# A change to a kernel

A Trainium2 kernel in raw Bass. Each change is traced through the code before it is run; then its result is given, and at the end why.

## The inputs

From the reference program:

~~~python
kernel_name = 'mk_xattn_seq_d4_seqx_r8_6295c4'
~~~

The reference program's inputs, by name, type and shape:

~~~text
x: float32 [4, 256, 512]
ctx_4096: float32 [4, 64, 512]
fside_BxSxS_0: float32 [4, 256, 256]
mask_BxS2_ik0: int32 [4, 64]
L0_xattn_lora_B: float32 [8, 512, 64]
L0_xattn_router_W: float32 [8, 512]
L0_xattn_router_b: float32 [8]
L1_xattn_Wq: float32 [512, 512]
L1_xattn_bq: float32 [512]
L1_xattn_Wk: float32 [512, 512]
L1_xattn_bk: float32 [512]
L1_xattn_Wv: float32 [512, 512]
L1_xattn_bv: float32 [512]
L1_xattn_Wo: float32 [512, 512]
L1_xattn_bo: float32 [512]
L1_xattn_ln_g: float32 [512]
L1_xattn_ln_b: float32 [512]
~~~

## The kernel

This version passes the check below. Parts that the changes do not touch are left out, as marked.

~~~python
from contextlib import ExitStack
import concourse.bass as bass
from concourse import mybir
ALU = mybir.AluOpType
ACT = mybir.ActivationFunctionType
F32 = mybir.dt.float32
F32R = mybir.dt.float32r
BF16 = mybir.dt.bfloat16
I32 = mybir.dt.int32
U32 = mybir.dt.uint32
AX_X = mybir.AxisListType.X
P = 128
B, S, H = 4, 256, 512
V = 64
NH, HD = 32, 16
NE, R = 8, 64
KC = H // P
ST = S // P
HC = P // HD
NBLK, LAYERS = 4, 2
UNITS = NBLK * LAYERS
TOPK = 8
SLOPE = 0.01
LORA_SCALE = 32.0 / R
QK_SCALE = HD ** -0.5
MASKED = -1e30
TAKEN = -2.0 ** 127
TAKEN_SCALE = -2.0 ** -119
TAKEN_BIAS = -255.0
NAN_LIMIT = 1e4
LN_EPS = 1e-5
PART = 2 * HD
STACKED = 3 * PART + 4
BANKS = 8
BANK = 512
WARM_UP = 5
POOL_LN = ()
LOADS = "xyz0 ctxT x0 loraB wk xyz1 x1 small wq wv wo"
PE_STEPS = """
mb0:0 dist0_0:7 dist0_1:5 lora0:6 dist0_2:2 dist0_3:4 router0:0 keys:6,7 lora1:2 mixed0:0,1 router1:2 values:4,5
mixed1:2,0 dist1_0:7 adjT0:4,5 ua0:3,6 ub0 uc0 dist1_1:4 dist1_2:5 ua1:1,2 qa0:7,3 qb0 dist1_3:6 ub1 sc0_0:4,5 qc0
uc1 sc0_1:0,1 lora2:6 adjT1:2,3 router2:0 dist2_0:1 sc0_2:4,5 sc0_3:6,7 qa1:3,2 dist2_1:7 qb1 dist2_2:4 shift0:5
dist2_3:1 lora3:6 mixed2:0,3 router3:5 sc1_0:6,7 qc1 ua2:0,4 w0_0:2,3 sc1_1:6,7 ub2 sc1_2:2,3 w0_1:6,7 uc2 w0_2:2,3
w0_3:6,7 at0_0:0,1,5 at0_1 at0_2 at0_3 sc1_3:6,7 qa2:3,2 qb2 shift1:0 mixed3:6,7 norm0:4,5 qc2 sc2_0:0,1 rows0:5,4
oa0 sc2_1:0,1 ob0 w1_0:2,3 oc0 sc2_2:6,7 w1_1:0,1 ua3:5,2 sc2_3:6,7 ub3 uc3 w1_2:6,7 shift2:5 at1_0:0,1,3 at1_1
w1_3:4,5 at1_2 at1_3 rows1:7,4 qa3:2,6 qb3 norm1:0,1 qc3 wa0_0:2,3,0 wb0_0 sc3_0:0,1 wc0_0 wd0_0 oa1 sc3_1:0,1
sc3_2:2,3 ob1 w2_0:0,1 oc1 w2_1:2,3 sc3_3:0,1 ga0_0:7,6 gb0_0 w2_2:2,3 at2_0:0,1,5 at2_1 gc0_0 gd0_0 w2_3:2,3
shift3:7 at2_2 at2_3 rows2:2,7 wa1_0:4,6,1 wb1_0 wc1_0 wd1_0 norm2:0,1 wa0_1:5,3,0 wb0_1 wc0_1 oa2 wd0_1 ob2 oc2
ga1_0:6,0 gb1_0 w3_0:4,5 gc1_0 gd1_0 w3_1:4,5 ga0_1:1,2 gb0_1 gc0_1 w3_2:6,7 at3_0:4,5,3 at3_1 dist3_0:0 w3_3:6,7
gd0_1 at3_2 at3_3 wa1_1:1,6,1 wb1_1 wc1_1 adjT2:4,5 dist3_1:7 wd1_1 wa0_2:3,2,0 wb0_2 wc0_2 norm3:0,1 wd0_2 ga1_1:7,6
gb1_1 gc1_1 gd1_1 ga0_2:2,0 gb0_2 gc0_2 gd0_2 wa2_0:6,1,1 wa1_2:7,3,0 wb1_2 wb2_0 wc1_2 wd1_2 wc2_0 rows3:0,2 oa3 ob3
oc3 ga1_2:6,7 gb1_2 gc1_2 gd1_2 wd2_0 wa0_3:0,4,0 wb0_3 wc0_3 wd0_3 ga2_0:7,5 gb2_0 gc2_0 gd2_0 dist3_2:2 dist3_3:3
wa1_3:6,1,1 wb1_3 wc1_3 ga0_3:5,4 wd1_3 gb0_3 gc0_3 gd0_3 adjT3:2,3 wa3_0:1,7,0 wb3_0 wc3_0 ga1_3:2,5 gb1_3 wd3_0
gc1_3 gd1_3 ga3_0:3,4 gb3_0 gc3_0 wa0_4:0,6,0 gd3_0 wb0_4 wc0_4 wd0_4 wa2_1:3,4,1 wb2_1 wc2_1 wd2_1 ga0_4:7,5 gb0_4
wa3_1:1,3,0 gc0_4 gd0_4 ga2_1:6,2 gb2_1 gc2_1 gd2_1 wb3_1 wc3_1 wd3_1 wa1_4:0,4,1 wb1_4 wc1_4 ga3_1:3,1 gb3_1 wd1_4
gc3_1 gd3_1 wa2_2:5,2,0 wb2_2 wc2_2 wd2_2 ga1_4:1,3 gb1_4 gc1_4 gd1_4 wa3_2:7,6,1 wb3_2 wc3_2 wd3_2 ga2_2:4,0 gb2_2
gc2_2 gd2_2 ga3_2:7,2 gb3_2 gc3_2 gd3_2 wa1_5:4,6,1 wb1_5 wc1_5 wd1_5 wa2_3:0,2,0 wb2_3 wc2_3 ga1_5:3,6 wd2_3 gb1_5
gc1_5 gd1_5 ga2_3:1,0 gb2_3 gc2_3 wa3_3:4,2,1 wb3_3 wc3_3 wd3_3 gd2_3 wa1_6:7,1,0 wb1_6 wc1_6 wd1_6 ga3_3:5,6 gb3_3
gc3_3 gd3_3 wa2_4:0,2,1 wb2_4 wc2_4 wd2_4 ga1_6:1,4 gb1_6 wa3_4:7,5,0 wb3_4 ga2_4:2,3 gc1_6 gd1_6 wc3_4 wd3_4 gb2_4
gc2_4 gd2_4 ga3_4:4,6 gb3_4 gc3_4 gd3_4 wa0_5:0,3,1 wb0_5 wc0_5 wd0_5 wa2_5:2,4,0 wb2_5 wc2_5 ga0_5:1,7 wd2_5 gb0_5
gc0_5 gd0_5 wa3_5:3,5,1 wb3_5 wc3_5 wd3_5 ga2_5:0,7 gb2_5 gc2_5 gd2_5 wa0_6:5,4,0 wb0_6 wc0_6 wd0_6 ga3_5:6,2 gb3_5
gc3_5 gd3_5 wa2_6:3,1,1 wb2_6 wc2_6 wd2_6 ga0_6:2,0 gb0_6 gc0_6 gd0_6 wa3_6:6,4,0 wb3_6 wc3_6 wd3_6 ga2_6:7,5 gb2_6
gc2_6 gd2_6 ga3_6:1,0 wa0_7:3,4,0 wb0_7 wc0_7 wd0_7 gb3_6 gc3_6 gd3_6 wa2_7:5,7,1 wb2_7 wc2_7 wd2_7 ga0_7:2,0 gb0_7
gc0_7 ga2_7:3,4 gb2_7 gc2_7 gd2_7 wa3_7:5,6,1 wb3_7 wc3_7 wd3_7 wa1_7:2,3,0 wb1_7 wc1_7 wd1_7 ga3_7:1,5 gb3_7 gd0_7
gc3_7 gd3_7 ga1_7:3,7 gb1_7 gc1_7 gd1_7
"""
ACT_STEPS = """
sq0 low0 rE0 lbh wqh low1 mh0_0 rE1 mh0_1 kh kb0 sq1 woh mh1_0 adjC0 xh0_0 mh1_1 xh0_1 sq2 qh0_0 xb0_0 qf0_0 qh0_1
xb0_1 qf0_1 xh1_0 low2 adjC1 xh1_1 rE2 kb1 qh1_0 sh0 qf1_0 xb1_1 low3 mh2_0 mh2_1 vb0 qh1_1 qf1_1 rE3 xb1_0 ex0_0
ex0_1 ex0_2 ex0_3 xh2_0 xh2_1 kb2 ac0_0 ac0_1 qh2_0 sh1 ah0_0 qh2_1 ah0_1 xb2_0 qf2_0 mh3_1 qf2_1 xb2_1 mh3_0 vb1
ex1_0 dev0 ex1_1 kb3 sh2 ex1_2 xh3_0 ex1_3 xh3_1 fh ph0_0 ac1_1 ac1_0 vb2 qf3_0 qh3_0 ph0_1 qf3_1 ah1_0 qh3_1 xb3_0
uh0_0 uh0_1 ah1_1 ex2_0 ex2_1 dev1 sq3 ex2_2 ph1_1 ex2_3 sh3 ph1_0 xb3_1 ph0_3 ph0_2 ac2_1 ac2_0 uh1_1 ah2_0 vb3
uh0_2 ah2_1 uh1_0 uh0_3 ex3_0 dev2 ex3_1 ex3_2 ph1_3 ph1_2 ph0_4 ex3_3 ac3_0 ac3_1 ph0_5 uh1_2 uh1_3 uh0_4 ph2_0
ah3_0 uh0_5 ph2_1 ah3_1 ph1_4 ph1_5 uh1_5 ph0_6 uh1_4 uh2_0 adjC2 ph0_7 uh2_1 dev3 ph1_7 uh0_7 ph1_6 uh0_6 uh1_7
ph3_0 uh1_6 ph3_1 adjC3 uh3_0 ph2_2 ph0_9 uh3_1 ph0_8 ph2_3 uh0_8 ph3_2 uh0_9 uh2_2 ph1_8 ph3_3 uh2_3 ph1_9 uh3_3
uh3_2 ph2_4 uh1_9 uh1_8 ph2_5 uh2_5 ph3_5 ph3_4 ph1_10 uh2_4 uh3_4 uh3_5 ph1_11 ph2_6 ph0_10 ph2_7 ph0_11 uh1_11
uh1_10 uh2_7 uh2_6 ph3_7 ph3_6 ph1_12 ph1_13 uh3_6 ph2_8 uh3_7 uh1_12 uh1_13 ph2_9 ph3_8 uh2_8 ph3_9 uh2_9 uh3_8
uh3_9 ph2_11 ph2_10 ph1_15 uh0_10 uh0_11 ph3_10 ph3_11 uh2_10 uh2_11 ph0_12 ph0_13 uh3_10 uh3_11 ph2_13 uh0_12 uh0_13
ph2_12 uh2_13 ph3_13 uh2_12 ph3_12 ph0_15 uh3_12 ph0_14 uh3_13 ph2_15 ph2_14 ph1_14 uh0_14 uh0_15 uh2_14 ph3_15
uh2_15 ph3_14 uh3_14 uh3_15 uh1_15 uh1_14
"""
DVE_STEPS = """
mr fa a_ready fm init near0_0 rA0 near0_1 near0_3 near0_2 rB0 rA1 mk ml0_0 rB1 kl vr ml0_1 near1_0 ml1_0 raw0_0
nan0_0 raw0_1 xl0_0 nan0_1 ml1_1 xl0_1 near1_1 near1_2 near1_3 raw1_0 mx0_0 nan1_0 raw1_1 mx0_1 xl1_0 nan1_1 rA2
mx0_3 xl1_1 mx0_2 near2_0 rB2 near2_1 sl0 near2_2 ml2_0 mx1_0 ml2_1 rA3 near2_3 rB3 mx1_1 raw2_0 mx1_2 nan2_0 raw2_1
nan2_1 xl2_0 xl2_1 mx1_3 rc0 sl1 dv0_0 dv0_1 al0_0 al0_1 mx2_0 ml3_1 mx2_1 ml3_0 st0_0 ce0_0 st0_1 mx2_2 ce0_1 ln0
mx2_3 raw3_0 nan3_0 sl2 raw3_1 nan3_1 xl3_0 lk0_0:0 xl3_1 rc1 fl lk0_1:2 dv1_1 dv1_0 al1_0 mx3_0 ul0_0 ul0_1 al1_1
mx3_1 mx3_2 st1_0 ce1_0 st1_1 mx3_3 ce1_1 ln1 lk1_1:1 lk1_0:0 pt0_0 lk0_2:3 pt0_1 lk0_3:2 sl3 rc2 dv2_0 dv2_1 al2_0
al2_1 ul1_0 ul0_2 ul1_1 st2_0 st2_1 ce2_0 pt1_0 ul0_3 lk1_2:1 ce2_1 ln2 pt0_2 pt1_1 lk1_3:0 lk0_4:2 pt0_3 lk0_5:3
# ... lines 90 to 102 left out
POOL_STEPS = """
# ... lines 104 to 109 left out
SP_STEPS = """
kst ld_xyz2 ks0 ld_x2 qsh0 qs0 ld_x3 sd0 qsh1 qs1 ks1 sd1 ld_fs qsh2 qs2 sd2 ks2 ld_xyz3 qsh3 sd3 ks3 qs3
"""
def steps_of(text):
    steps = []
    for word in text.split():
        name, _, where = word.partition(":")
        kind = name.rstrip("0123456789_")
        b, _, i = name[len(kind):].partition("_")
        steps.append((kind, int(b or 0), int(i or 0), tuple(int(k) for k in where.split(",") if k)))
    return steps
def xattn_graph_kernel(nc, xT, ctx, ctxT, mask, maskT, fsideT, lora_BT, router_WT, router_b,
                       WqT, bq_cols, WkT, bk_cols, WvT, bv, WoT, bo, ln_g, ln_b, out):
    pe_steps, act_steps, dve_steps, pool_steps, sp_steps = [
        steps_of(text) for text in (PE_STEPS, ACT_STEPS, DVE_STEPS, POOL_STEPS, SP_STEPS)]
    nth, steps_by_kind = {}, {}
    for steps in (pe_steps, act_steps, dve_steps, pool_steps, sp_steps):
        for kind, b, i, _ in steps:
            of_kind = steps_by_kind.setdefault(kind, [])
            nth[kind, b, i] = len(of_kind)
            of_kind.append((b, i))
    banks_of, p_buf, p_holder, u_buf, u_holder, read_before, holder = {}, {}, {}, {}, {}, {}, {}
    for kind, b, i, where in pe_steps:
        if kind == "wa":
            where, (u,) = where[:2], where[2:]
            u_buf[b, i], u_holder[b, i] = u, holder.get(("u", u))
            holder["u", u] = (b, i)
        if where:
            banks_of[kind, b, i] = where
            read_before[kind, b, i] = list(dict.fromkeys(holder[k] for k in where if k in holder))
        for part, k in enumerate(where):
            holder[k] = (kind, b, i, 0 if kind in ("keys", "values", "adjT", "sc", "w") else part)
    for kind, b, i, where in dve_steps:
        if kind == "lk":
# ... lines 144 to 146 left out
    with stack:
        def sb(name, shape, dt=F32, where=stack):
            return where.enter_context(nc.sbuf_tensor(name, shape, dt))
        def sem(name):
            return stack.enter_context(nc.semaphore(name))
        def under(*tensors):
            with ExitStack() as early:
                return [sb(name, shape, dt, early) for name, shape, dt in tensors]
        points = sb("points", [P, B, ST, H])
        adj = sb("adj", [P, B, KC, H], F32R)
        ident = sb("ident", [P, P])
        ident_h = sb("ident_h", [P, P], BF16)
# ... lines 159 to 203 left out
        half_col = sb("half_col", [P, 2])
        top8 = sb("top8", [P, KC, TOPK])
        bq_col = sb("bq_col", [P, KC])
        bk_col = sb("bk_col", [P, KC])
# ... lines 208 to 210 left out
        mask_col = sb("mask_col", [P, B])
        a_router = points[:, 3].rearrange("p t h -> p (t h)")[:, 0:KC * (R + NE)]\
            .rearrange("p (k n) -> p k n", k=KC)
        bv_all = points[:, 2, 0]
        xyz = [xyz_0[:], points[:, 1, 0], xyz_0[:], xyz_0[:]]
        xyz_n = [xyz_n0[:], points[:, 1, 1], xyz_n0[:], xyz_n0[:]]
        att_hi = adj[:, 2, 0:2].rearrange("p m (t s) -> p (m t) s", s=S)
        wo_hi = adj[:, 3]
        x_bo = [points[:, b].rearrange("p t h -> p (t h)").rearrange("p (c s) -> p c s", c=KC) for b in range(B)]
        front = ExitStack()
        def fb(name, shape, dt=F32):
            return sb(name, shape, dt, front)
        loraB_hi = fb("loraB_hi", [P, KC, H], F32R)
        loraB_raw, = under(("loraB_raw", [P, KC, H], F32))
# ... lines 225 to 248 left out
        for b in (0, 1):
            p_hi[b] = sb(f"p_hi{b}", [P, ST * H], F32R)
            p_lo[b] = sb(f"p_lo{b}", [P, ST * H], F32R)
        u_hi = sb("u_hi", [P, 2, KC, S], F32R)
        u_lo = sb("u_lo", [P, 2, KC, S], F32R)
        p_hi[2] = sb("p_hi2", [P, ST * H], F32R)
        p_lo[2] = sb("p_lo2", [P, ST * H], F32R)
        p_hi[3], p_lo[3] = p_hi3, p_lo3
        psum = [stack.enter_context(nc.psum_tensor(f"slot{k}", [P, 2 * BANK], F32)) for k in range(BANKS // 2)]
# ... lines 258 to 292 left out
        logits_ready = sem("logits_ready")
        mix_ready = sem("mix_ready")
        mixT_lo_ready = sem("mixT_lo_ready")
        raw_ready = sem("raw_ready")
        x1_ready = sem("x1_ready")
        x1_lo_ready = sem("x1_lo_ready")
        ctx_filled = sem("ctx_filled")
        k_lo_ready = sem("k_lo_ready")
        v_ready = sem("v_ready")
        near_ready = sem("near_ready")
        max_ready = sem("max_ready")
        shift_lo = sem("shift_lo")
        inv_ready = sem("inv_ready")
        att_ready = sem("att_ready")
        att_lo_ready = sem("att_lo_ready")
        var_ready = sem("var_ready")
        scale_ready = sem("scale_ready")
        centered = sem("centered")
        ln_dve = sem("ln_dve")
        fs_lo_ready = sem("fs_lo_ready")
        p_full_ready = sem("p_full_ready")
        u_lo_ready = sem("u_lo_ready")
        points_ready = sem("points_ready")
        sq_ready = sem("sq_ready")
        low_ready = sem("low_ready")
        lge_ready = sem("lge_ready")
        mixT_hi_ready = sem("mixT_hi_ready")
        x1_hi_ready = sem("x1_hi_ready")
        x_bo_ready = sem("x_bo_ready")
        q_ready = sem("q_ready")
        q_hi_ready = sem("q_hi_ready")
        k_hi_ready = sem("k_hi_ready")
        loraB_hi_ready = sem("loraB_hi_ready")
        wq_hi_ready = sem("wq_hi_ready")
        adj_copied = sem("adj_copied")
        shift_hi = sem("shift_hi")
        v_blk_ready = sem("v_blk_ready")
        prob_ready = sem("prob_ready")
        att_read = sem("att_read")
        att_hi_ready = sem("att_hi_ready")
        wo_hi_ready = sem("wo_hi_ready")
        dev_ready = sem("dev_ready")
        normed = sem("normed")
        fs_hi_ready = sem("fs_hi_ready")
        p_hi_ready = sem("p_hi_ready")
        u_hi_ready = sem("u_hi_ready")
        pool_step = sem("pool_step")
        idents = sem("idents")
        blk_consts = sem("blk_consts")
        k_stack_zero = sem("k_stack_zero")
        k_blk_zero = sem("k_blk_zero")
        rows_set = sem("rows_set")
        loraB_lo_ready = sem("loraB_lo_ready")
        wq_lo_ready = sem("wq_lo_ready")
        wo_lo_ready = sem("wo_lo_ready")
        k_blk_ready = sem("k_blk_ready")
        diag_ready = sem("diag_ready")
        half_ready = sem("half_ready")
        q_lo_ready = sem("q_lo_ready")
        adj_ready = sem("adj_ready")
        ln_pool = sem("ln_pool")
        p_lo_ready = sem("p_lo_ready")
        k_stored = sem("k_stored")
        k_stacked = sem("k_stacked")
        q_hi_stacked = sem("q_hi_stacked")
        q_lo_stacked = sem("q_lo_stacked")
        shift_stacked = sem("shift_stacked")
        stored = sem("stored")
        def after(eng, signal, kind, b=0, i=0, each=1):
            eng.wait_ge(signal, each * (nth[kind, b, i] + 1))
        def loaded(eng, name, count=1):
            eng.wait_ge(loads[name], 16 * count)
        def wait_ln(eng, b):
            if b in POOL_LN:
                after(eng, ln_pool, "pln", b)
            else:
                after(eng, ln_dve, "ln", b)
        def chain(eng, step):
            count = [0]
            def link(ins):
                count[0] += 1
                ins.then_inc(step, 1)
                eng.wait_ge(step, count[0])
            return link
        def flat(x, pattern="p c n -> p (c n)"):
            return x[:].rearrange(pattern)
        def half_of(x, i):
            return x[:, 2 * i:2 * i + 2].rearrange("p c n -> p (c n)")
        def unit(kind, n):
            return steps_by_kind[kind][n]
        def bank(kind, b, i=0, part=0):
            k = banks_of[kind, b, i][part]
            return psum[k // 2][:, (k % 2) * BANK:(k % 2 + 1) * BANK]
        def both_banks(kind, b, i=0):
            return psum[banks_of[kind, b, i][0] // 2]
        k_bounce = [nc.dram_tensor(f"k_{part}_bounce", (KC, P, B, V), F32, kind="Internal").ap()
                    for part in ("hi", "lo")]
        block = stack.enter_context(nc.Block())
        @block.sync
        def _(sp):
            def load(dst, src, name):
                sp.dma_start(dst, src).then_inc(loads[name], 16)
            def chunks(w):
                return w.rearrange("(c p) n -> p c n", p=P)
            def load_x(b):
                src = xT.rearrange("(c p) (b s) -> b p c s", p=P, b=B)[b]
                for c in range(0, KC, 2):
                    load(x_in[b % 2][:, c:c + 2], src[:, c:c + 2], f"x{b}_{c // 2}")
            def load_xyz(b):
                load(xyz[b][0:V, :], ctx[b], f"xyz{b}")
                load(xyz_n[b][0:V, :], ctx[b], f"xyz{b}")
            def load_first(name):
# ... lines 405 to 425 left out
                elif name == "small":
                    load(bk_col[:], bk_cols, "bk")
                    load(bq_col[:], bq_cols, "bq")
                    sp.dma_start(bo_col[:], bo.rearrange("(c p) -> p c", p=P), allow_slow_non_contiguous=True)\
                        .then_inc(loads["bo_col"], 16)
            for name in LOADS.split():
                load_first(name)
            def stack_queries(part, q, signal):
                for j in range(HC // 2):
                    sp.dma_start(q_stack[PART * part:PART * (part + 1), j::HC // 2, :].bitcast(F32),
                                 q[PART * j:PART * (j + 1)].bitcast(F32)).then_inc(signal, 16)
            for kind, b, i, _ in sp_steps:
                if kind == "ld_xyz":
                    after(sp, dist_done, "dist", 2 if b == 3 else 0, 3)
                    load_xyz(b)
                elif kind == "ld_x":
                    after(sp, x1_ready, "nan", b - 2, 0)
                    after(sp, x1_ready, "nan", b - 2, 1)
                    load_x(b)
                elif kind == "kst":
                    for n, (part, ready, count) in enumerate(((kT_hi, k_hi_ready, KC), (kT_lo, k_lo_ready, KC))):
                        sp.wait_ge(ready, count)
                        sp.dma_start(k_bounce[n].rearrange("c p b v -> p c (b v)"), part[:].bitcast(F32))\
                            .then_inc(k_stored, 16)
                elif kind == "ks":
                    if b == 0:
                        sp.wait_ge(k_stored, 32)
                        sp.wait_ge(k_stack_zero, 1)
                    else:
                        after(sp, weights_done, "w", b - 1, KC - 1)
                    for part, which in enumerate((0, 1, 0)):
                        for a in range(2):
                            row = PART * part + HD * a
                            src = k_bounce[which].rearrange("c (j a d) b v -> b a d (c j) v", a=2, d=HD)[b, a]
                            sp.dma_start(k_stack[row:row + HD, :, a, :].bitcast(F32), src).then_inc(k_stacked, 16)
                elif kind == "qsh":
                    after(sp, q_hi_ready, "qh", b, 0, each=2)
                    after(sp, q_hi_ready, "qh", b, 1, each=2)
                    if b >= 1:
                        after(sp, weights_done, "w", b - 1, KC - 1)
                    else:
                        sp.wait_ge(values_done, 1)
                        sp.wait_ge(keys_done, 1)
                    stack_queries(0, q_hi, q_hi_stacked)
                    stack_queries(1, q_hi, q_hi_stacked)
                elif kind == "qs":
                    after(sp, q_lo_ready, "ql", b, 0)
                    after(sp, q_lo_ready, "ql", b, 1)
                    stack_queries(2, q_lo, q_lo_stacked)
                elif kind == "sd":
                    after(sp, shift_hi, "sh", b)
                    after(sp, shift_lo, "sl", b)
                    if b >= 1:
                        after(sp, weights_done, "w", b - 1, KC - 1)
                    sp.dma_start(q_stack[3 * PART:STACKED].bitcast(F32), shiftT[:].bitcast(F32))\
                        .then_inc(shift_stacked, 16)
                elif kind == "ld_fs":
                    after(sp, update_done, "uc", B - 1)
                    load(fs_raw[:], fsideT.rearrange("k (c p) o -> p k c o", p=P), "fs")
            for b, i in steps_by_kind["pt"]:
                if i // 2 == UNITS - 1:
                    after(sp, points_ready, "pt", b, i)
                    sp.dma_start(out[b, P * (i % 2):P * (i % 2 + 1), :], points[:, b, i % 2]).then_inc(stored, 16)
            sp.wait_ge(stored, 2 * 16 * B)
        @block.tensor
        def _(pe):
            def mm(dst, lhsT, rhs, start, stop):
                return pe.matmul(dst, lhsT, rhs, start=start, stop=stop, skip_group_check=True)
            def split_products(ps, w_hi, w_lo, y_hi, y_lo, rows, cols):
                for c in cols:
                    for step, (w, y) in enumerate(((w_hi, y_hi), (w_lo, y_hi), (w_hi, y_lo))):
                        for k in rows:
                            last = mm(ps(c), w[:, k, c * P:(c + 1) * P], y[:, k, :], step == k == 0 and c % 2 == 0,
                                      step == 2 and k == KC - 1)
                return last
            def wait_read(kind, b, i, part):
                if kind == "lora":
                    after(pe, low_ready, "low", b)
                elif kind == "router":
                    after(pe, mix_ready, "rB", b, each=ST)
                elif kind == "mixed":
                    after(pe, mixT_lo_ready, "ml", b, part)
                elif kind == "ua":
                    after(pe, raw_ready, "raw", b, part)
                elif kind == "qa":
                    after(pe, q_ready, "qf", b, part, each=2)
                    after(pe, q_hi_ready, "qh", b, part, each=2)
                elif kind == "keys":
                    pe.wait_ge(k_lo_ready, KC)
# ... lines 515 to 528 left out
                elif kind == "at":
                    if part < 2:
                        after(pe, att_read, "ac", b, part)
                    else:
                        after(pe, inv_ready, "rc", b)
                elif kind == "norm":
                    after(pe, att_ready, "dv", b, part)
                elif kind == "rows":
                    if b in POOL_LN:
                        after(pe, normed, "nm", b, each=ST)
                    else:
                        after(pe, centered, "ce", b, part)
                elif kind == "wa":
                    after(pe, u_lo_ready, "ul", b, 2 * i + part)
                elif kind == "ga":
                    after(pe, points_ready, "pt", b, 2 * i + part)
            def cols_of(kind, b, i=0):
                return lambda c: bank(kind, b, i, c // 2)[:, (c % 2) * S:(c % 2 + 1) * S]
            pe.wait_ge(idents, 1)
            warm = psum[pe_steps[0][3][0] // 2]
            for n in range(WARM_UP):
                mm(warm[:, 0:P], ident[:], ident[:], True, True)
            for kind, b, i, _ in pe_steps:
                for held in read_before.get((kind, b, i), ()):
                    wait_read(*held)
                if kind == "lora":
# ... lines 555 to 558 left out
                    for k in range(KC):
                        if k % 2 == 0:
                            loaded(pe, f"x{b}_{k // 2}")
                        last = mm(ps[0:R + NE, 0:S], a_router[:, k, :], x_in[b % 2][:, k, :], k == 0, k == KC - 1)
                    last.then_inc(lora_done, 1)
                elif kind == "mb":
                    pe.wait_ge(ones_ready, 1)
                    pe.wait_ge(mask_row_ready, 1)
                    mm(bank("mb", b)[:, 0:B * V], ones_row[:], mask_row[:], True, True).then_inc(mask_spread, 1)
                elif kind == "keys":
                    ps = both_banks("keys", b)
                    loaded(pe, "wk")
                    pe.wait_ge(ctx_filled, 1)
                    for c in range(KC):
                        for k in range(KC):
                            last = mm(ps[:, c * B * V:(c + 1) * B * V], wk[:, k, c * P:(c + 1) * P], ctx_m[:, k, :],
                                      k == 0, k == KC - 1)
                    last.then_inc(keys_done, 1)
                elif kind == "values":
# ... lines 578 to 580 left out
                    for j in range(B // 2):
                        for k in range(KC):
                            last = mm(ps[:, j * H:(j + 1) * H], ctx_t[:, k, j * P:(j + 1) * P], wv[:, k, :],
                                      k == 0, k == KC - 1)
                    last.then_inc(values_done, 1)
# ... lines 586 to 592 left out
                elif kind == "dist":
                    loaded(pe, f"xyz{b}", 2)
                    after(pe, sq_ready, "sq", b)
                    pe.wait_ge(dve_consts, 2)
                    mm(bank("dist", b, i), xyz[b][:, i * P:(i + 1) * P], xyz_n[b], True, True).then_inc(dist_done, 1)
                elif kind == "adjT":
                    pe.wait_ge(idents, 2)
# ... lines 600 to 640 left out
                elif kind == "rows":
                    after(pe, x_bo_ready, "xb", b, 0, each=2)
                    after(pe, x_bo_ready, "xb", b, 1, each=2)
                    for t in range(ST):
                        for k in range(KC):
                            pe.matmul(bank("rows", b, 0, t)[:, k * P:(k + 1) * P], x_bo[b][:, k, t * P:(t + 1) * P],
                                      ident[:], start=k == 0, stop=False, is_transpose=True, skip_group_check=True)
                elif kind == "sc":
                    ps = both_banks("sc", b, i)
# ... lines 650 to 652 left out
                    for j in range(2):
                        c = 2 * (i % 2) + j
                        last = mm(ps[:, j * H:(j + 1) * H], q_hi[:, c, t * P:(t + 1) * P],
                                  k_blk_hi[:, c].rearrange("p h v -> p (h v)"), True, True)
                    last.then_inc(scores_done, 1)
# ... lines 658 to 664 left out
                elif kind == "w":
# ... lines 666 to 670 left out
                    for j in range(4):
                        pair = 4 * ((j + i) % KC) + j
                        last = mm(ps[:, j * S:(j + 1) * S],
                                  k_stack[0:STACKED, pair].rearrange("p h v -> p (h v)"), q_stack[0:STACKED, pair, :],
                                  True, True)
                    last.then_inc(weights_done, 1)
                elif kind == "at":
# ... lines 678 to 681 left out
                    for j in range(4):
                        c = (j + i) % KC
                        mm(ps[PART * j:PART * (j + 1), c * S:(c + 1) * S], v_blk[:, 4 * c + j, :],
                           probT[:, i % 2, j * S:(j + 1) * S], True, True)
                    for j in range(4):
                        c = (j + i) % KC
                        last = mm(sums[PART * c:PART * (c + 1), 0:S], sum_cols[:, j, :],
                                  probT[:, i % 2, j * S:(j + 1) * S], i == 0, i == KC - 1)
                    last.then_inc(attend_done, 1)
                elif kind == "norm":
# ... lines 692 to 694 left out
                    for c in (0, 2, 1, 3):
                        rows = slice(2 * PART * (c // 2), 2 * PART * (c // 2 + 1))
                        last = mm(ps[:, c * S:(c + 1) * S], row_of[rows, c % 2, :], inv_sums[rows, :], True, True)
                    last.then_inc(norm_done, 1)
                elif kind in ("oa", "ob", "oc"):
# ... lines 700 to 702 left out
                    for t in {"oa": (0, 1), "ob": (0,), "oc": (1,)}[kind]:
                        for k in (0, 1) if kind == "oa" else (2, 3):
                            for step, (aa, ww) in enumerate(((att_hi, wo_hi), (att_hi, wo_lo), (att_lo, wo_hi))):
                                last = mm(bank("rows", b, 0, t), aa[:, k, t * P:(t + 1) * P], ww[:, k, :],
                                          False, step == 2 and k == KC - 1)
                    if kind == "ob":
                        last.then_inc(half_output, 1)
                    elif kind == "oc":
                        last.then_inc(output_done, 1)
                elif kind == "wa":
                    after(pe, p_hi_ready, "ph", b, 2 * i)
                    pe.wait_ge(fs_lo_ready, 1)
                    cols = cols_of("wa", b, i)
                    for m in range(KC):
                        for ww in (fs_hi, fs_lo):
                            mm(cols(m), p_hi[b][:, m * P:(m + 1) * P], ww[:, i % NBLK, 0, :],
                               ww is fs_hi and m % 2 == 0, False)
                elif kind == "wb":
                    after(pe, p_lo_ready, "pl", b, 2 * i)
                    after(pe, p_hi_ready, "ph", b, 2 * i + 1)
                    cols = cols_of("wa", b, i)
                    for m in range(KC):
                        mm(cols(m), p_lo[b][:, m * P:(m + 1) * P], fs_hi[:, i % NBLK, 0, :], False, False)
                    for m in range(KC):
                        for ww in (fs_hi, fs_lo):
                            mm(cols(m), p_hi[b][:, H + m * P:H + (m + 1) * P], ww[:, i % NBLK, 1, :], False, False)
                elif kind in ("wc", "wd"):
                    after(pe, p_lo_ready, "pl", b, 2 * i + 1)
                    cols = cols_of("wa", b, i)
                    for m in (0, 1) if kind == "wc" else (2, 3):
                        last = mm(cols(m), p_lo[b][:, H + m * P:H + (m + 1) * P], fs_hi[:, i % NBLK, 1, :], False, True)
                    last.then_inc(wp_half if kind == "wc" else wp_done, 1)
                elif kind in ("ga", "gb"):
                    if kind == "ga":
                        after(pe, adj_ready, "diag", b)
                    after(pe, u_hi_ready, "uh", b, 2 * i + (kind == "gb"))
                    for o in range(ST):
                        for m in (0, 1) if kind == "ga" else (2, 3):
                            mm(bank("ga", b, i, o), u_hi[:, u_buf[b, i], m, o * P:(o + 1) * P], adj[:, b, m, :],
                               m == 0, False)
                elif kind in ("gc", "gd"):
                    o = 0 if kind == "gc" else 1
                    after(pe, u_lo_ready, "ul", b, 2 * i)
                    after(pe, u_lo_ready, "ul", b, 2 * i + 1)
                    for m in range(KC):
                        last = mm(bank("ga", b, i, o), u_lo[:, u_buf[b, i], m, o * P:(o + 1) * P],
                                  adj[:, b, m, :], False, m == KC - 1)
                    last.then_inc(spread_half if kind == "gc" else spread_done, 1)
        @block.scalar
        def _(act):
            act.dma_start(mask_row_i[:], mask.rearrange("b v -> (b v)").unsqueeze(0)).then_inc(loads["mask_all"], 16)
            act.dma_start(a_router[:, :, R:R + NE], router_WT.rearrange("(c p) n -> p c n", p=P))\
               .then_inc(loads["routerW"], 16)
            act.dma_start(rb_all[:], router_b.unsqueeze(0).broadcast_to([P, NE])).then_inc(loads["rb"], 16)
            for kind, b, i, _ in act_steps:
                if kind == "sq":
                    loaded(act, f"xyz{b}", 2)
                    act.activation(xyz_n[b][V:P, :], xyz_n[b][0:V, :], ACT.Square).then_inc(sq_ready, 1)
                elif kind == "lbh":
                    loaded(act, "loraB")
                    act.activation(flat(loraB_hi), flat(loraB_raw), ACT.Copy).then_inc(loraB_hi_ready, 1)
                elif kind == "wqh":
                    loaded(act, "wq")
                    act.activation(flat(wq_hi), flat(wq_raw), ACT.Copy).then_inc(wq_hi_ready, 1)
                elif kind == "kh":
                    loaded(act, "bk")
                    act.wait_ge(keys_done, 1)
                    ps = both_banks("keys", 0)
                    for c in range(KC):
# ... lines 772 to 781 left out
                elif kind == "adjC":
# ... lines 783 to 785 left out
                    act.wait_ge(dve_consts, 3)
                    act.activation(adj[:, b].rearrange("p m n -> p (m n)"),
                                   both_banks("adjT", b)[:].bitcast(BF16), ACT.Relu,
                                   bias=taken_bias[:], scale=TAKEN_SCALE).then_inc(adj_copied, 1)
# ... lines 790 to 839 left out
                elif kind == "kb":
# ... lines 841 to 846 left out
                    for j in range(KC):
                        rows = slice(PART * j, PART * (j + 1))
                        for a in range(2):
                            act.activation(k_blk_hi[rows, :, 2 * j + a, :],
# ... lines 851 to 953 left out
            def low_part(lo, full, hi, parts, ready):
                n = lo.shape[1] // parts
                for k in range(parts):
                    cut = slice(k * n, (k + 1) * n)
                    pool.tensor_tensor(lo[:, cut], full[:, cut], hi[:, cut].bitcast(F32), ALU.subtract)\
                        .then_inc(ready, 1)
# ... lines 960 to 1019 left out
        def _(dve):
# ... lines 1021 to 1025 left out
            for kind, b, i, _ in dve_steps:
# ... lines 1027 to 1084 left out
                elif kind in ("rA", "rB"):
# ... lines 1086 to 1093 left out
                    else:
# ... lines 1095 to 1097 left out
                        for t in range(ST):
                            dve.scalar_tensor_tensor(mix[:, t], tiles[:, t, 0:R].unsqueeze(1).broadcast_to([P, NE, R]),
                                                     inv[:, t:t + 1],
                                                     lge[:, t].unsqueeze(2).broadcast_to([P, NE, R]),
                                                     ALU.mult, ALU.mult).then_inc(mix_ready, 1)
                elif kind == "ml":
                    after(dve, mixT_hi_ready, "mh", b, i)
                    dve.tensor_tensor(half_of(mixT_lo, i), bank("mixed", b, 0, i), half_of(mixT_hi, i).bitcast(F32),
                                      ALU.subtract).then_inc(mixT_lo_ready, 1)
                elif kind == "raw":
                    raw = half_of(x_in[b % 2], i)
                    after(dve, update_done if i else update_half, "uc" if i else "ub", b)
                    dve.scalar_tensor_tensor(raw, bank("ua", b, 0, i), LORA_SCALE, raw, ALU.mult, ALU.add)\
                       .then_inc(raw_ready, 1)
                elif kind == "nan":
# ... lines 1113 to 1121 left out
                    link(dve.scalar_tensor_tensor(y, raw, 0.0, held, ALU.max, ALU.min))
                    link(dve.tensor_scalar(held.bitcast(U32), raw, 0.0, 0.0, ALU.mult, ALU.is_equal))
                    dve.copy_predicated(y, held.bitcast(U32), raw).then_inc(x1_ready, 1)
                elif kind == "xl":
# ... lines 1126 to 1141 left out
                elif kind == "rc":
# ... lines 1143 to 1147 left out
                    link(dve.tensor_copy(inv_hi[:], inv_full[:]))
                    dve.scalar_tensor_tensor(inv_sums[:], inv_hi[:].bitcast(F32), half_col[:, 1:2], inv_full[:], ALU.mult,
                                             ALU.subtract).then_inc(inv_ready, 1)
                elif kind == "dv":
                    after(dve, att_read, "ac", b, i)
                    after(dve, norm_done, "norm", b)
                    dve.tensor_tensor(half_of(attT, i), half_of(attT, i), both_banks("norm", b)[:, i * BANK:(i + 1) * BANK],
                                      ALU.mult).then_inc(att_ready, 1)
                elif kind == "al":
                    after(dve, att_hi_ready, "ah", b, i)
# ... lines 1158 to 1163 left out
                elif kind == "rd":
# ... lines 1165 to 1168 left out
                    dve.scalar_tensor_tensor(to_norm[:, b], mean_var[:, b, :, 0], -1.0, rstd[:, b],
                                             ALU.mult, ALU.mult).then_inc(scale_ready, 1)
                elif kind == "ce":
                    loaded(dve, "ln", 2)
                    after(dve, var_ready, "st", b, i)
                    dve.scalar_tensor_tensor(points[:, b, i], bank("rows", b, 0, i), mean_var[:, b, i, 0:1], g_all[:],
                                             ALU.subtract, ALU.mult).then_inc(centered, 1)
                elif kind == "ln":
                    after(dve, dev_ready, "dev", b)
# ... lines 1178 to 1180 left out
                    for t in range(ST):
                        last = dve.scalar_tensor_tensor(points[:, b, t], points[:, b, t], rstd[:, b, t:t + 1],
                                                        b_all[:], ALU.mult, ALU.add)
                    last.then_inc(ln_dve, 1)
                elif kind == "fl":
                    dve.wait_ge(fs_hi_ready, 1)
                    dve.tensor_tensor(fs_lo[:], fs_raw[:], fs_hi[:].bitcast(F32), ALU.subtract)\
                       .then_inc(fs_lo_ready, 1)
                elif kind == "lk":
                    if p_holder[b, i]:
                        after(dve, p_lo_ready, "pl", *p_holder[b, i])
                    else:
                        after(dve, x1_ready, "nan", B - 1, 0)
                        after(dve, x1_ready, "nan", B - 1, 1)
                    if i < 2:
                        wait_ln(dve, b)
                    else:
                        after(dve, points_ready, "pt", b, i - 2)
                    pts = points[:, b, i % 2]
                    dve.scalar_tensor_tensor(p_full[:, p_buf[b, i]], pts, SLOPE, pts, ALU.mult, ALU.max)\
                       .then_inc(p_full_ready, 1)
                elif kind == "ul":
                    u = u_buf[b, i // 2]
                    after(dve, u_hi_ready, "uh", b, i)
                    dve.tensor_tensor(half_of(u_lo[:, u], i % 2), bank("wa", b, i // 2, i % 2),
                                      half_of(u_hi[:, u], i % 2).bitcast(F32), ALU.subtract).then_inc(u_lo_ready, 1)
                elif kind == "pt":
                    pts = points[:, b, i % 2]
                    after(dve, spread_done if i % 2 else spread_half, "gd" if i % 2 else "gc", b, i // 2)
                    dve.scalar_tensor_tensor(pts, bank("ga", b, i // 2, i % 2), 1.0 / (TOPK + 1), pts,
                                             ALU.mult, ALU.add).then_inc(points_ready, 1)
def kernel(**inputs):
    import numpy as np
    import concourse.bacc as bacc
    from concourse.bass_utils import run_bass_kernel_spmd
    a = {k: np.asarray(v) for k, v in inputs.items()}
    ctx = a["ctx_4096"]
    arrays = {
        "xT": a["x"].reshape(B * S, H).T,
        "ctx": ctx,
        "ctxT": ctx.reshape(B * V, H).T,
        "mask": a["mask_BxS2_ik0"],
        "maskT": a["mask_BxS2_ik0"].T,
        "fsideT": a["fside_BxSxS_0"].transpose(0, 2, 1),
        "lora_BT": a["L0_xattn_lora_B"].transpose(0, 2, 1).reshape(NE * R, H),
        "router_WT": a["L0_xattn_router_W"].T,
        "router_b": a["L0_xattn_router_b"],
        "WqT": a["L1_xattn_Wq"].T, "bq": a["L1_xattn_bq"].reshape(KC, P).T,
        "WkT": a["L1_xattn_Wk"].T, "bk": a["L1_xattn_bk"].reshape(KC, P).T,
        "WvT": a["L1_xattn_Wv"].T, "bv": a["L1_xattn_bv"],
        "WoT": a["L1_xattn_Wo"].T, "bo": a["L1_xattn_bo"],
        "ln_g": a["L1_xattn_ln_g"], "ln_b": a["L1_xattn_ln_b"],
    }
    arrays = {k: np.ascontiguousarray(v) for k, v in arrays.items()}
    nc = bacc.Bacc("TRN2", target_bir_lowering=False, num_devices=1)
    args = [nc.dram_tensor(f"in_{k}", v.shape, mybir.dt.from_np(v.dtype), kind="ExternalInput").ap()
            for k, v in arrays.items()]
    out = nc.dram_tensor("out_points", (B, S, H), F32, kind="ExternalOutput").ap()
    xattn_graph_kernel(nc, *args, out)
    r = run_bass_kernel_spmd(nc, [{f"in_{k}": v for k, v in arrays.items()}], core_ids=[0])
    return r.results[0]["out_points"]
~~~

## The check

Each version is built for the chip and then run in the instruction-level simulator with its race detector on. The run must end, and the outputs must be finite and agree with the reference within bounds. A version can fail by a data race, a semaphore race, a deadlock, NaN or inf, wrong values, a read of memory that it has not written, or a refusal by the build. The simulator fills memory that was never written with NaN and refuses most reads of bytes that still belong to an earlier tile. The race detector takes semaphore waits and drains, with what follows from them, as order. Queue order serves between TensorE's matmuls and transposes, except in the row-tile case below; on another engine it does not order a compute instruction's write after an earlier compute instruction's read, whatever the distance. It also counts as data races, when nothing orders them, two engines on one PSUM bank and 32-partition quadrant, reads included; two matmuls from different row tiles of one tiling mode into one bank and quadrant; and two Pool instructions in which different Q7 cores both read or both write the same 16 partitions, the cores being counted from each operand's start partition. A wait on an engine's compute instruction covers its earlier compute instructions. Most reads of SBUF or PSUM bytes last written under another tensor's name are refused, padding included.

## Change 1, to the kernel above

~~~diff
--- before.py
+++ after.py
@@ -62,7 +62,7 @@
 gc3_5 gd3_5 wa2_6:3,1,1 wb2_6 wc2_6 wd2_6 ga0_6:2,0 gb0_6 gc0_6 gd0_6 wa3_6:6,4,0 wb3_6 wc3_6 wd3_6 ga2_6:7,5 gb2_6
 gc2_6 gd2_6 ga3_6:1,0 wa0_7:3,4,0 wb0_7 wc0_7 wd0_7 gb3_6 gc3_6 gd3_6 wa2_7:5,7,1 wb2_7 wc2_7 wd2_7 ga0_7:2,0 gb0_7
 gc0_7 ga2_7:3,4 gb2_7 gc2_7 gd2_7 wa3_7:5,6,1 wb3_7 wc3_7 wd3_7 wa1_7:2,3,0 wb1_7 wc1_7 wd1_7 ga3_7:1,5 gb3_7 gd0_7
-gc3_7 gd3_7 ga1_7:3,7 gb1_7 gc1_7 gd1_7
+gc3_7 gd3_7 ga1_7:3,7,4 gb1_7 gc1_7 gd1_7
 """
 ACT_STEPS = """
 sq0 low0 rE0 lbh wqh low1 mh0_0 rE1 mh0_1 kh kb0 sq1 woh mh1_0 adjC0 xh0_0 mh1_1 xh0_1 sq2 qh0_0 xb0_0 qf0_0 qh0_1
@@ -314,6 +314,8 @@
         u_lo_ready = sem("u_lo_ready")
         points_ready = sem("points_ready")
         sq_ready = sem("sq_ready")
+        tail_spread = sem("tail_spread")
+        tail_ready = sem("tail_ready")
         low_ready = sem("low_ready")
         lge_ready = sem("lge_ready")
         mixT_hi_ready = sem("mixT_hi_ready")
@@ -358,6 +360,10 @@
         q_lo_stacked = sem("q_lo_stacked")
         shift_stacked = sem("shift_stacked")
         stored = sem("stored")
+        tail = steps_by_kind["pt"][-1]
+        tail_cols = (slice(0, H // 2), slice(H // 2, H))
+        def tail_half(part):
+            return bank("ga", tail[0], UNITS - 1, 1 + part)[:, 0:H // 2]
         def after(eng, signal, kind, b=0, i=0, each=1):
             eng.wait_ge(signal, each * (nth[kind, b, i] + 1))
         def loaded(eng, name, count=1):
@@ -483,10 +489,15 @@
                     after(sp, update_done, "uc", B - 1)
                     load(fs_raw[:], fsideT.rearrange("k (c p) o -> p k c o", p=P), "fs")
             for b, i in steps_by_kind["pt"]:
-                if i // 2 == UNITS - 1:
+                if (b, i) == tail:
+                    for part, cols in enumerate(tail_cols):
+                        sp.wait_ge(tail_ready, part + 1)
+                        sp.dma_start(out[b, P * (i % 2):P * (i % 2 + 1), cols], points[:, b, i % 2, cols])\
+                          .then_inc(stored, 16)
+                elif i // 2 == UNITS - 1:
                     after(sp, points_ready, "pt", b, i)
                     sp.dma_start(out[b, P * (i % 2):P * (i % 2 + 1), :], points[:, b, i % 2]).then_inc(stored, 16)
-            sp.wait_ge(stored, 2 * 16 * B)
+            sp.wait_ge(stored, 2 * 16 * B + 16)
         @block.tensor
         def _(pe):
             def mm(dst, lhsT, rhs, start, stop):
@@ -738,12 +749,24 @@
                     after(pe, u_hi_ready, "uh", b, 2 * i + (kind == "gb"))
                     for o in range(ST):
                         for m in (0, 1) if kind == "ga" else (2, 3):
+                            if (b, 2 * i + o) == tail:
+                                for part, cols in enumerate(tail_cols):
+                                    mm(tail_half(part), u_hi[:, u_buf[b, i], m, o * P:(o + 1) * P], adj[:, b, m, cols],
+                                       m == 0, False)
+                                continue
                             mm(bank("ga", b, i, o), u_hi[:, u_buf[b, i], m, o * P:(o + 1) * P], adj[:, b, m, :],
                                m == 0, False)
                 elif kind in ("gc", "gd"):
                     o = 0 if kind == "gc" else 1
                     after(pe, u_lo_ready, "ul", b, 2 * i)
                     after(pe, u_lo_ready, "ul", b, 2 * i + 1)
+                    if (b, 2 * i + o) == tail:
+                        for part, cols in enumerate(tail_cols):
+                            for m in range(KC):
+                                last = mm(tail_half(part), u_lo[:, u_buf[b, i], m, o * P:(o + 1) * P],
+                                          adj[:, b, m, cols], False, m == KC - 1)
+                            last.then_inc(tail_spread, 1)
+                        continue
                     for m in range(KC):
                         last = mm(bank("ga", b, i, o), u_lo[:, u_buf[b, i], m, o * P:(o + 1) * P],
                                   adj[:, b, m, :], False, m == KC - 1)
@@ -1206,6 +1229,13 @@
                                       half_of(u_hi[:, u], i % 2).bitcast(F32), ALU.subtract).then_inc(u_lo_ready, 1)
                 elif kind == "pt":
                     pts = points[:, b, i % 2]
+                    if (b, i) == tail:
+                        for part, cols in enumerate(tail_cols):
+                            dve.wait_ge(tail_spread, part + 1)
+                            dve.scalar_tensor_tensor(pts[:, cols], tail_half(part),
+                                                     1.0 / (TOPK + 1), pts[:, cols], ALU.mult, ALU.add)\
+                               .then_inc(tail_ready, 1)
+                        continue
                     after(dve, spread_done if i % 2 else spread_half, "gd" if i % 2 else "gc", b, i // 2)
                     dve.scalar_tensor_tensor(pts, bank("ga", b, i // 2, i % 2), 1.0 / (TOPK + 1), pts,
                                              ALU.mult, ALU.add).then_inc(points_ready, 1)
~~~

### Trace

1. Diff, in order.
 - `PE_STEPS`: `ga1_7:3,7` becomes `ga1_7:3,7,4`, which gives that step a third PSUM bank.
 - Semaphores: `tail_spread` and `tail_ready` are added.
 - Helpers: `tail` is the last `pt` step, `tail_cols` is columns 0:256 and 256:512, and `tail_half(part)` is the first 256 columns of `ga` bank `1 + part`.
 - SP: the tail tile leaves as two DMAs gated by `tail_ready`, and the final wait on `stored` grows by 16.
 - PE `ga`/`gb`: the tail output is written as two 256-column matmuls.
 - PE `gc`/`gd`: the same split, with `tail_spread` incremented per half and `spread_done` skipped.
 - DVE `pt`: two half-width updates, incrementing `tail_ready` and not `points_ready`.

2. Which step is `tail`? `steps_by_kind["pt"][-1]` comes from `DVE_STEPS`, whose end is left out. PE ends `ga1_7 gb1_7 gc1_7 gd1_7`. With DVE in queue order, a `pt` of another unit placed after those of (1,7) is possible in principle. The third bank, however, exists only on `ga1_7`, and `1 + part` names the banks of an odd output tile. The printed lines fit (1,15), and the rest is traced with it. This remains an unseen line.

3. Parsing. `where` for `ga1_7` is (3,7,4). The two-way slice `where[:2]` applies only to `wa`. `banks_of["ga",1,7]` keeps all three, so `tail_half(0)` is bank 7 and `tail_half(1)` is bank 4, each `[:, 0:256]`, 1 KiB of a 2 KiB bank. `bank` is defined after `tail_half`, but before any call. The name resolves.

4. Who held bank 4? Reading backwards: `ga3_7:1,5`, `wa1_7:2,3`, `wa3_7:5,6`, then `ga2_7:3,4`. The holder is ("ga",2,7,1). Bank 3 is held by `wa1_7` part 1. Bank 7 is held by `wa2_7:5,7` part 1. Therefore `read_before` gains `wait_read("ga",2,7,1)`, which runs `after(pe, points_ready, "pt", b, 2 * i + part)`, that is pt2_15. Its DVE read of bank 4 is finished before the first tail matmul enters bank 4, so that conflict is closed.

5. Can that added wait deadlock? pt2_15 needs `gd2_7`, which PE issued before `wa3_7`, well ahead of `ga1_7`. A cycle would need DVE to place pt2_15 behind an instruction that needs `ga1_7` or later, such as pt1_14 or pt1_15. pt1_15 is last. The position relative to pt1_14 is in the omitted lines. `ga3_7:1,5` gives no evidence on it, but pt2_15 has its input two units earlier than pt1_14, so no printed line supports a cycle.

6. Accumulation bits. For o=1, `ga` runs m=0 with start true into bank 7, then m=0 with start true into bank 4, then m=1 into both without start. The Trainium skill's PSUM page says a `first_mm` clears a whole 2 KiB bank over the written quadrants. Had both halves lain in one bank, the second start would have wiped the first half's bits. Here the banks are 7 and 4, and o=0 is in bank 3. `gb` adds m=2,3 with `m == 0` false. `gd` adds four `u_lo` products per half. Each half receives 4 + 4 products, the same terms as before: `adj[:, b, m, cols]` is 256 columns, matching the 256-column output. Values are preserved.

7. Operand legality. lhsT is [128,128] F32R, rhs is [128,256] F32R with unit step, and the output is fp32 within one bank. Other products in this kernel already run with S = 256 columns of this dtype. On DVE there is one PSUM input, `tail_half`, and one SBUF input `pts[:, cols]`, both fp32, which keeps to the one-PSUM-input rule.

8. `tail_spread` sequence. `gd1_7` has o=1, equal to tail 15. Part 0: m=0..3 into bank 7, and the last increments to 1. Part 1: four into bank 4, and the last increments to 2. The increments are on the matmuls, which complete in program order by the Trainium skill's TensorE page, so value 1 covers every write of bank 7 from `ga`, `gb` and `gd`. DVE waits for 1, reads bank 7 while PE may be writing bank 4, then waits for 2 and reads bank 4. PE and DVE are never in one bank together. `gc1_7` wrote bank 3 and still increments `spread_half` for pt1_14.

9. Does anyone miss the skipped increments? `spread_done` for `gd1_7` is the last of its 32 counts, since `gd1_7` ends the PE list; earlier `gd` numbers do not shift. `points_ready` for the tail is the last of the `pt` counts. Printed waits on it are `lk` (i-2, at most 13), `ga` holders (none follows `ga1_7`), and SP, whose tail case now uses `tail_ready`. The partly omitted engine bodies have no printed use of pt1_15.

10. SBUF ordering of `points[:,1,1]`. Previous writer pt1_13: lk1_15 waited on DVE for `points_ready` of pt1_13, so the read of its result is ordered. Is the new in-place write ordered after lk1_15's read? Queue order on DVE does not serve. `tail_spread` ≥ 1 comes after PE waited `u_lo_ready` for 14 and 15, which follow `wa`..`wd`, which waited `ph` and `pl` products made from `p_full`. The wait reaches back to lk1_15. The two halves touch columns 0:256 and 256:512, disjoint from each other.

11. `tail_ready` goes 1 then 2 by DVE instructions in order; SP waits 1 then 2. Part 0's DMA reads columns 0:256 while DVE writes 256:512: no overlap. Destination columns of `out` are also disjoint, with 1 KiB rows. Each new semaphore has one incrementing engine, so no other increment can meet these waits.

12. Count on `stored`. There are 8 final `pt` tiles: 7 whole DMAs plus 2 halves make 9 × 16 = 144. The wait is 2·16·4 + 16 = 144. Equal, and it can be met only by all nine.

13. Control flow. In `ga` the `continue` skips only the full-width matmul of that m; in `gd` and `pt` it goes to the next step, and both are the last branches of their loops. Reassigning `cols` in PE is harmless, because every `wa`..`wd` step sets it again first. Two more semaphores come beside the visible list of under a hundred, against the 256 on the core, of which some are reserved; the hidden list is not summed.

14. Weighing. No fault follows from the printed lines. The riskiest new access is the start matmul into bank 4, formerly read by DVE for pt2_15; `read_before` with `after(pe, points_ready, "pt", ...)` closes it. The residual risk is the omitted DVE order (the tail's identity and pt2_15's place). The forecast is that the version passes.

Verdict before the run: it passes the check (chance of passing: 93 in 100).

### Result

The version passed the check. It also gave the right result on a Trainium2 chip.

## Why change 1 passed

A near version failed with a data race:

~~~text
PsumBankConflict: PSUM bank conflict (core 0): DVE READ(slot3) and the earlier PE WRITE(slot3) both use PSUM bank 7, partitions 0-31, and nothing orders them: the earlier instruction is PE instruction #2210 and engine DVE is only synchronized with PE instructions through #2206.
Prior Instruction I-3421 :  PE Matmult out=[dt.float32@slot3_set+768:[[1024, 128], [1, 256]]] in=[dt.float32r@adj_set+3840:[[8192, 128], [1, 256]], dt.float32r@u_lo_set+896:[[2048, 128], [1, 128]]] start_tensor_calc=False stop_tensor_calc=True tile_size=(128, 128) tile_position=(0, 0)  update:S[tail_spread]++1
[cut]
~~~

From that version to this one:

~~~diff
--- before.py
+++ after.py
@@ -63,5 +63,5 @@
 gc2_6 gd2_6 ga3_6:1,0 wa0_7:3,4,0 wb0_7 wc0_7 wd0_7 gb3_6 gc3_6 gd3_6 wa2_7:5,7,1 wb2_7 wc2_7 wd2_7 ga0_7:2,0 gb0_7
 gc0_7 ga2_7:3,4 gb2_7 gc2_7 gd2_7 wa3_7:5,6,1 wb3_7 wc3_7 wd3_7 wa1_7:2,3,0 wb1_7 wc1_7 wd1_7 ga3_7:1,5 gb3_7 gd0_7
-gc3_7 gd3_7 ga1_7:3,7 gb1_7 gc1_7 gd1_7
+gc3_7 gd3_7 ga1_7:3,7,4 gb1_7 gc1_7 gd1_7
 """
 ACT_STEPS = """
@@ -363,4 +363,6 @@
         tail = steps_by_kind["pt"][-1]
         tail_cols = (slice(0, H // 2), slice(H // 2, H))
+        def tail_half(part):
+            return bank("ga", tail[0], UNITS - 1, 1 + part)[:, 0:H // 2]
         def after(eng, signal, kind, b=0, i=0, each=1):
             eng.wait_ge(signal, each * (nth[kind, b, i] + 1))
@@ -748,4 +750,9 @@
                     for o in range(ST):
                         for m in (0, 1) if kind == "ga" else (2, 3):
+                            if (b, 2 * i + o) == tail:
+                                for part, cols in enumerate(tail_cols):
+                                    mm(tail_half(part), u_hi[:, u_buf[b, i], m, o * P:(o + 1) * P], adj[:, b, m, cols],
+                                       m == 0, False)
+                                continue
                             mm(bank("ga", b, i, o), u_hi[:, u_buf[b, i], m, o * P:(o + 1) * P], adj[:, b, m, :],
                                m == 0, False)
@@ -755,7 +762,7 @@
                     after(pe, u_lo_ready, "ul", b, 2 * i + 1)
                     if (b, 2 * i + o) == tail:
-                        for cols in tail_cols:
+                        for part, cols in enumerate(tail_cols):
                             for m in range(KC):
-                                last = mm(bank("ga", b, i, o)[:, cols], u_lo[:, u_buf[b, i], m, o * P:(o + 1) * P],
+                                last = mm(tail_half(part), u_lo[:, u_buf[b, i], m, o * P:(o + 1) * P],
                                           adj[:, b, m, cols], False, m == KC - 1)
                             last.then_inc(tail_spread, 1)
@@ -1226,5 +1233,5 @@
                         for part, cols in enumerate(tail_cols):
                             dve.wait_ge(tail_spread, part + 1)
-                            dve.scalar_tensor_tensor(pts[:, cols], bank("ga", b, i // 2, i % 2)[:, cols],
+                            dve.scalar_tensor_tensor(pts[:, cols], tail_half(part),
                                                      1.0 / (TOPK + 1), pts[:, cols], ALU.mult, ALU.add)\
                                .then_inc(tail_ready, 1)
~~~

The easiest place to break is the early start of DVE: `dve.wait_ge(tail_spread, part + 1)` lets it read half 0 while PE still issues the four `u_lo` matmuls of half 1. `tail_half` keeps this safe. It maps part 0 to bank 7 and part 1 to bank 4, the bank added by `ga1_7:3,7,4`.

The near version sliced one bank with `[:, cols]`. Its message names a DVE READ of slot3 against PE's WRITE at `slot3_set+768`. Offset 768 is 512 + 256, the second half of bank 7. `adj_set+3840` is 2048 + 3·512 + 256, so batch 1, m = 3, columns from 256. DVE was synchronized through PE #2206 and the write is #2210: exactly the `KC` = 4 matmuls of half 1. The columns are disjoint, but the rule counts bank and 32-partition quadrant. The check and the Trainium skill's PSUM page both state it, and the page reports a hardware error for such overlaps. The near version on a chip is not run.

Two further lines matter. The extra bank enters `read_before`, so PE waits for pt2_15's `points_ready` before writing bank 4. The start matmuls of the two halves also fall in different banks, so neither clears the other's written-bits.

The trace in hindsight. Step 8 decided it: value 1 of `tail_spread` covers bank 7 while the remaining matmuls write bank 4. Steps 4 and 6 close the former reader of bank 4 and the start flags. The count in step 12 holds: 7·16 + 2·16 = 144 = 2·16·4 + 16. Step 2 rested on left-out `DVE_STEPS` lines; the near message's offsets (batch 1, `u_lo_set+896` = 3·256 + 128, so o = 1) fit (1,15). Step 5 left pt2_15's place in the DVE list open; the completed run shows no deadlock. Steps 9 and 13 left hidden uses and the semaphore total open; the pass shows that neither stops this version.

To carry over. When a tile's last PSUM update is split so that one engine reads the first part while TensorE still writes the second, check that the parts lie in different banks or quadrants, since disjoint columns of one bank do not count. Also check that any added bank brings a wait on its former reader.
